# A change to a kernel

A Trainium2 kernel in raw Bass. Each change is traced through the code before it is run; then its result is given, and at the end why.

## The inputs

From the reference program:

~~~python
kernel_name = 'mk_xattn_ffn_d2_seqx_r8_6f5bc6'
~~~

The reference program's inputs, by name, type and shape:

~~~text
x: float32 [4, 256, 256]
ctx_2048: float32 [4, 512, 256]
mask_BxS2_ik0: int32 [4, 512]
L0_xattn_Wq: float32 [256, 256]
L0_xattn_bq: float32 [256]
L0_xattn_Wk: float32 [256, 256]
L0_xattn_bk: float32 [256]
L0_xattn_Wv: float32 [256, 256]
L0_xattn_bv: float32 [256]
L0_xattn_Wo: float32 [256, 256]
L0_xattn_bo: float32 [256]
L0_xattn_ln_gamma: float32 [256]
L0_xattn_ln_beta: float32 [256]
L0_xattn_residual_scale: float32 []
L0_ffn_w_router: float32 [8, 256]
L0_ffn_wg: float32 [8, 640, 256]
L0_ffn_wu: float32 [8, 640, 256]
L0_ffn_wd: float32 [8, 256, 640]
L0_ffn_sg: float32 [2, 640, 256]
L0_ffn_su: float32 [2, 640, 256]
L0_ffn_sd: float32 [2, 256, 640]
L1_xattn_Wq: float32 [256, 256]
L1_xattn_bq: float32 [256]
L1_xattn_Wkv: float32 [256, 512]
L1_xattn_bkv: float32 [512]
L1_xattn_Wp: float32 [256, 256]
L1_xattn_bp: float32 [256]
L1_ffn_Wr: float32 [256, 8]
L1_ffn_Wg: float32 [8, 256, 176]
L1_ffn_Wu: float32 [8, 256, 176]
L1_ffn_Wd: float32 [8, 176, 256]
L1_ffn_Sg: float32 [256, 704]
L1_ffn_Su: float32 [256, 704]
L1_ffn_Sd: float32 [704, 256]
L1_ffn_Wsg: float32 [256, 1]
~~~

## The kernel

This version passes the check below. Parts that the changes do not touch are left out, as marked.

~~~python
import math
from contextlib import ExitStack
import concourse.bass as bass
from concourse import mybir
F32 = mybir.dt.float32
F32R = mybir.dt.float32r
BF16 = mybir.dt.bfloat16
F16 = mybir.dt.float16
I32 = mybir.dt.int32
ALU = mybir.AluOpType
ACT = mybir.ActivationFunctionType
AX = mybir.AxisListType
P = 128
BATCH, SEQ, KEYS, D = 4, 256, 512, 256
# ... lines 15 to 17 left out
KT = KEYS // P
# ... lines 19 to 35 left out
        self.ring, self.ahead, self.before, self.after = ring, ahead, before, after
        self.reach, self.last = ring // steps, NE + before + after - 1
# ... lines 38 to 84 left out
    last = None
# ... lines 86 to 112 left out
def norm_block(nc, sh, sem, tag, router, experts, dram):
    with ExitStack() as ctx:
        def sb(name, shape, dt=F32):
            return ctx.enter_context(nc.sbuf_tensor(f"{name}_{tag}", shape, dt))
# ... lines 117 to 255 left out
def attention0_block(nc, sh, dram, sem):
# ... lines 257 to 262 left out
    with ExitStack() as ctx:
        def sb(name, shape, dt=F32):
            return ctx.enter_context(nc.sbuf_tensor(name, shape, dt))
# ... lines 266 to 278 left out
        values = sb("values", [P, KT, H, ROW])
        exp_max_now = sb("exp_max_now", [P, KT])
        probs = [sb(f"probs{i}", [P, 4, W]) for i in range(KT)]
# ... lines 282 to 286 left out
        ctx_in, ctx_hi_done, ctx_split, clip_turn = sem("ctx_in"), sem("ctx_hi_done"), sem("ctx_split"), sem("clip_turn")
# ... lines 288 to 293 left out
        with nc.Block() as block:
            @block.sync
            def _(sp):
                sp.dma_start(sh.x[:, :, :], dram["x"]).then_inc(x_in, 16)
                sp.dma_start(weights_raw[:, 0:CUT], dram["weights"][:, 0:CUT]).then_inc(w0_in, 16)
                sp.dma_start(ctx_raw[:, :, :], dram["ctx"][0]).then_inc(ctx_in, 16)
# ... lines 300 to 321 left out
                def load_ctx(batch):
                    sp.wait_ge(ctx_split, batch)
                    sp.dma_start(ctx_raw[:, :, :], dram["ctx"][batch % BATCH]).then_inc(ctx_in, 16)
# ... lines 325 to 334 left out
                sp.wait_ge(ctx_in, 16 * (BATCH + 2))
            @block.gpsimd
            def _(pool):
# ... lines 338 to 366 left out
                with pool.Fori(0, BATCH) as b:
                    pool.wait_ge(clip_done, 4 * QUADS * b + 2)
                    pool.sem_inc(clip_turn, 1)
                    pool.tensor_copy(exp_max_now[:, :], sh.exp_max[:, bass.ds(b * KT, KT), 0]).then_inc(max_set, 1)
                    pool.wait_ge(max_set, b + 1)
                    for g in range(QUADS):
                        group = QUADS * b + g
                        for i in range(KT):
# ... lines 375 to 382 left out
            def _(pe):
# ... lines 384 to 390 left out
                def fill_values(pair):
                    for kt in range(2 * pair, 2 * pair + 2):
                        rows = slice(kt * P, (kt + 1) * P)
                        last = three_pass(
                            pe, proj[0][:, kt % 2 * D:(kt % 2 + 1) * D],
# ... lines 396 to 404 left out
                def weigh(group, quad, i):
                    pe.wait_ge(clip_done, 4 * group + i + 3)
                    for h in range(4):
                        last = pe.matmul(out[quad % 2][h * ROW:(h + 1) * ROW, 0:W],
                                         values[:, i, quad * 4 + h, :],
                                         probs[i][:, h, :], start=i == 0, stop=i == KT - 1, skip_group_check=True)
# ... lines 411 to 423 left out
                pe.wait_ge(ctx_split, 1)
# ... lines 425 to 435 left out
                with pe.Fori(0, BATCH) as b:
                    for g in range(QUADS):
                        group, n = QUADS * b + g, 2 * b + g // 2 + 2
                        batch = (b + 1) % BATCH
                        for i in range(3):
                            pe.wait_ge(exp_done, 4 * group + i + 2)
                            scores(g, i + 1)
                            if g % 2 == 1 and i == 0:
# ... lines 444 to 449 left out
                                if g == 1:
                                    pe.wait_ge(ctx_split, b + 2)
# ... lines 452 to 478 left out
            def _(act):
# ... lines 480 to 502 left out
                with act.Fori(0, BATCH) as b:
                    for g in range(QUADS):
                        group, par = QUADS * b + g, g % 2
                        for i in range(KT):
# ... lines 507 to 517 left out
            def _(dve):
# ... lines 519 to 541 left out
                def split(n):
                    dve.tensor_copy(ctx_hi[:, :, :], ctx_raw[:, :, :]).then_inc(ctx_hi_done, 1)
                    dve.wait_ge(ctx_hi_done, n + 1)
                    dve.tensor_tensor(ctx_lo[:, :, :], ctx_raw[:, :, :], ctx_hi[:, :, :].bitcast(F32),
                                      ALU.subtract).then_inc(ctx_split, 1)
# ... lines 547 to 555 left out
                dve.wait_ge(ctx_in, 16)
# ... lines 557 to 583 left out
                with dve.Fori(0, BATCH) as b:
                    for g in range(QUADS):
# ... lines 586 to 590 left out
                        if g == 0:
                            take_values(1, 2 * b + 2)
                            dve.wait_ge(ctx_in, 16 * b + 32)
# ... lines 594 to 599 left out
def project_block(nc, sh, sem, tag, name):
    with ExitStack() as ctx:
        def sb(n, shape, dt=F32):
            return ctx.enter_context(nc.sbuf_tensor(f"{n}_{tag}", shape, dt))
# ... lines 604 to 676 left out
class Experts:
    def __init__(self, nc, ctx, sem, ffn):
        w, S, tag = ffn.width, ffn.ring, ffn.name
        def sb(n, shape, dt=F32):
            return ctx.enter_context(nc.sbuf_tensor(f"{n}_{tag}", shape, dt))
# ... lines 682 to 711 left out
def experts_block(nc, sh, dram, sem, own, out=None, ctx_early=None):
# ... lines 713 to 725 left out
    with ExitStack() as ctx:
        def sb(n, shape, dt=F32):
            return ctx.enter_context(nc.sbuf_tensor(f"{n}_{tag}", shape, dt))
# ... lines 729 to 758 left out
        def nth(step, it=0):
# ... lines 760 to 1004 left out
                    hidden(u, u, max(u - 1, 0))
                    for step in range(L):
                        if u == UA - 2 * (L - step) + 1:
                            low(step, (KA + step) % S)
                    if u == UA - 2:
                        rows_low(0, 0)
                for half in range(2):
                    add(half, UA - 1 + half)
                dve.wait_ge(added, NT)
                dve.sem_inc(y_read, 2)
                with dve.Fori(0, TILES // G) as it:
                    for l in range(GK):
                        v, tile, s = it * GK + l, it * G + l // K, (KA + l + L) % S
                        dve.wait_ge(silu_done, v + UA + 1)
                        dve.tensor_tensor(third(hid, l), third(silu, l), pair[l % 3][0:w, TILE:2 * TILE],
                                          ALU.mult).then_inc(mul_done, 1)
                        rows_hidden_low(l - 1, v + UA - 1)
                        low(v + L, s)
                        if l % K == TURN:
                            rows_low(l // K + 1, tile + 1)
                rows_hidden_low(V - 1, UA + V - 1)
                dve.wait_ge(hid_ready, HA + V)
                for u in range(UB):
                    hidden(u, UA + V + u, DA + V + max(u - 1, 0))
                    step = V + u // 2 + L
                    if u % 2 == 0 and step < V + KB:
                        low(step, (KA + step) % S)
                    if UB - 5 <= u < UB - 1 and not out:
                        mix(u - UB + 5)
                if out:
                    mix(0)
                    mix(1)
                dve.wait_ge(mixed, 4 * TQ if out else 8 * TQ)
                add(0, DA + V + UB - 1)
                add(1, DA + V + UB)
                dve.wait_ge(added, 2 * NT)
                if out:
                    mix(2)
                    mix(3)
                    dve.wait_ge(mixed, 8 * TQ)
def keys_queries1_block(nc, sh, dram, sem):
    KH = KT * H
    TH = NT * H
    TB = H // 4
    STEPS = 11
    TURNS = BATCH * 2 * TB
    QTURNS = TH // 16
    with ExitStack() as ctx:
        def sb(n, shape, dt=F32):
            return ctx.enter_context(nc.sbuf_tensor(f"{n}_k1", shape, dt))
        ctx_hi, ctx_lo = sb("ctx_hi", [P, C, KEYS], F32R), sb("ctx_lo", [P, C, KEYS], F32R)
        ctx_raw = [sh.heads[:, b * NT // 2:(b + 1) * NT // 2, :].rearrange("p t d -> p (t d)").rearrange(
            "p (c n) -> p c n", c=C) for b in range(2)]
        room = sh.q_stack[:, :, :].rearrange("p a n -> p (a n)").bitcast(F32).rearrange("p (i n) -> p i n", i=4)
        keys, scaled, parts = (room[:, i, :].rearrange("p (h d) -> p h d", d=HD) for i in range(1, 4))
        stage, stage_int = sh.q_stage[:, 0:KH, :, :], sh.q_stage[:, KH:2 * KH, :, :]
        scale, inverse, rest = sb("scale", [P, KH]), sb("inverse", [P, KH]), sb("rest", [P, KH])
        values = sh.values
        ones, bias_parts = sb("ones", [2, P], F32R), sb("bias_parts", [2, 3 * D], F32R)
        bias = sh.rows[0:2, ROWS["bq1"]:ROWS["bq1"] + 3 * D]
        queries = sh.heads[:, :, :].rearrange("p t (h d) -> p (t h) d", h=H)
        q_inverse = sb("q_inverse", [P, TH])
        q_ints = sh.q_stack[:, :, :].rearrange("p a (h x d) -> p (a h) x d", h=2, x=4)
        stats, aggr = sb("stats", [P, NT, 6]), sb("aggr", [P, NT, 2])
        rstd, xn, minus_mean = sb("rstd", [P, NT]), sh.values[:, NK - NT:NK, :], sb("minus_mean", [P, NT])
        kv = ctx.enter_context(nc.psum_tensor("kv", [P, KT, 2 * D], F32))
        turn = [ctx.enter_context(nc.psum_tensor(f"turn{i}_k1", [P, 8 * P], BF16)) for i in range(2)]
        xt_banks = [ctx.enter_context(nc.psum_tensor(f"xt_bank{n}_k1", [P, 512], F32)) for n in range(2)]
        xt_banks += [tile[:, :].bitcast(F32) for tile in turn]
        kv_keys = kv[:, :, 0:D].rearrange("p k (h d) -> p k h d", d=HD)
        q_bank = kv[:, :, :].rearrange("p k (h d) -> p (k h) d", d=HD)
        ctx_in, ctx_hi_done, ctx_split = sh.ctx_in, sem("ctx_hi_k1"), sem("ctx_split_k1")
        kv_done, kv_read, dve_step = sem("kv_done"), sem("kv_read"), sem("dve_step_k1")
        ints_ready, ints_staged, stage_set = sem("ints_ready_k1"), sem("ints_staged_k1"), sem("stage_set")
        stage_done, turned, stacked = sem("stage_done_k1"), sem("turned_k1"), sem("stacked_k1")
        inverse_ready, parts_set, bias_set, mean_ready = (
            sem("inverse_ready"), sem("parts_set"), sem("bias_set"), sh.mean_ready)
        q_done, q_read, staged, v_most_ready, v_scale_step = (
            sem(n) for n in ("q_done", "q_read", "staged_q1", "v_most_ready", "v_scale_step"))
        with nc.Block() as block:
# ... lines 1085 to 1091 stand in the diff
                def thrice(tile):
                    return tile[:, :].unsqueeze(2).to_broadcast([P, KH, 3])
                def inverse_parts(batch):
                    pool.wait_ge(inverse_ready, batch + 1)
                    pool.wait_ge(turned, batch * 2 * TB + 1)
                    pool.tensor_copy(stage_int[:, :, 3, 0:3], thrice(inverse)).then_inc(parts_set, 1)
                    pool.wait_ge(parts_set, 4 * batch + 5)
                    pool.tensor_tensor(rest[:, :], inverse[:, :], stage_int[:, :, 3, 0], ALU.subtract).then_inc(parts_set, 1)
                    pool.wait_ge(parts_set, 4 * batch + 6)
                    pool.tensor_copy(stage_int[:, :, 3, 3:6], thrice(rest)).then_inc(parts_set, 1)
                    pool.wait_ge(parts_set, 4 * batch + 7)
                    pool.tensor_tensor(stage_int[:, :, 3, 6:9], thrice(rest), stage_int[:, :, 3, 3:6],
                                       ALU.subtract).then_inc(parts_set, 1)
                pool.sem_inc(parts_set, 4)
                pool.memset(stage[:, :, 3, :], 0.0).then_inc(stage_set, 1)
                pool.memset(stage_int[:, :, 3, :], 0.0).then_inc(stage_set, 1)
                pool.wait_ge(stage_set, 2)
                for batch in range(1, BATCH):
                    pool.wait_ge(ctx_in, 16 * batch + 16)
                    pool.wait_ge(kv_done, KT * batch + 1)
                    pool.tensor_scalar(ctx_hi[:, :, :], ctx_raw[batch % 2], 1.0, 0.0, ALU.mult,
                                       ALU.add).then_inc(ctx_hi_done, 1)
                    pool.wait_ge(ctx_hi_done, batch + C)
                    pool.tensor_tensor(ctx_lo[:, :, :], ctx_raw[batch % 2], ctx_hi[:, :, :].bitcast(F32),
                                       ALU.subtract).then_inc(ctx_split, 1)
                    if batch == 1:
                        pool.memset(sh.v_int[:, :, :, HD:], 0.0).then_inc(stage_set, 1)
                    inverse_parts(batch - 1)
                inverse_parts(BATCH - 1)
                pool.wait_ge(stage_done, BATCH)
                pool.wait_ge(ints_staged, BATCH + 1)
                pool.memset(q_ints[:, :, 3, :], 0.0).then_inc(stage_set, 1)
                pool.wait_ge(v_most_ready, 1)
                pool.partition_all_reduce(sh.v_scale[:, :], sh.v_inverse[:, :], P, bass.bass_isa.ReduceOp.max).then_inc(
                    v_scale_step, 1)
                pool.wait_ge(v_scale_step, 1)
                pool.tensor_scalar(sh.v_scale[:, :], sh.v_scale[:, :], 1.0 / 127.0, 1e-8, ALU.mult,
                                   ALU.max).then_inc(v_scale_step, 1)
                pool.wait_ge(turned, TURNS + 1)
                pool.memset(sh.q_stage[:, :, 3, :], 0.0).then_inc(stage_set, 1)
                pool.wait_ge(stage_set, 5)
                pool.wait_ge(v_scale_step, 2)
            @block.tensor
            def _(pe):
                pe.sem_inc(kv_done, 1)
                pe.sem_inc(turned, 1)
                def add_bias(out, lo, hi, start=True, stop=False):
                    return pe.matmul(out, ones[:, :], bias_parts[:, lo:hi], start=start, stop=stop, skip_group_check=True)
                def project(batch):
                    first = isinstance(batch, int)
                    pe.wait_ge(ctx_split, batch + 1)
                    pe.wait_ge(kv_read, 2 * batch + 2)
                    if not first:
                        for kt in range(KT):
                            add_bias(kv[:, kt, :], D, 3 * D)
                    for kt in range(KT):
# ... lines 1148 to 1159 stand in the diff
                        add_bias(kv[:, t // 2, (t % 2) * D:(t % 2 + 1) * D], 0, D, t % 2 == 0)
                    for t in range(NT):
                        cols, out = slice(t * P, (t + 1) * P), kv[:, t // 2, (t % 2) * D:(t % 2 + 1) * D]
                        last = three_pass(pe, out, lambda c: (sh.xt_hi[:, c, cols], sh.xt_lo[:, c, cols]),
                                          lambda c: weight(sh, "q1", c), start=False, stop=True, check=False)
                        if t % 4 == 3:
                            last.then_inc(q_done, 1)
                def turn_keys(b):
                    pe.wait_ge(sh.lo_ready, 4 * 2 * C)
                    pe.wait_ge(stage_done, b + 1)
                    pe.wait_ge(ints_staged, b + 2)
                    pe.wait_ge(parts_set, 4 * b + 8)
                    for n in range(2 * TB):
                        pe.wait_ge(stacked, b * 2 * TB + n + 1)
                        for j in range(2 * KT):
                            hp, kt = 2 * (n % TB) + j // KT, j % KT
                            at = kt * H + 2 * hp
                            last = pe.transpose(turn[n % 2][:, j * P:(j + 1) * P],
                                                (stage, stage_int)[n // TB][:, at:at + 2, :, :].rearrange("p h a d -> p (h a d)"),
                                                sh.ident_bf[:, :])
                        last.then_inc(turned, 1)
                project(0)
                transpose_split_pe(pe, sh, 3, xn, xt_banks)
                with pe.Fori(0, BATCH - 1) as b:
                    project(b + 1)
                    turn_keys(b)
                project_queries()
                turn_keys(BATCH - 1)
                pe.wait_ge(stage_set, 4)
                for n in range(QTURNS):
                    pe.wait_ge(staged, n // (QTURNS // 2) + 1)
                    pe.wait_ge(stacked, TURNS + n + 1)
                    for j in range(8):
                        pair = 8 * n + j
                        last = pe.transpose(turn[n % 2][:, j * P:(j + 1) * P],
                                            q_ints[:, 2 * pair:2 * pair + 2, :, :].rearrange("p h a d -> p (h a d)"),
                                            sh.ident_bf[:, :])
                    last.then_inc(turned, 1)
            @block.scalar
            def _(act):
                act.wait_ge(ctx_in, 16)
                for c in range(C):
                    act.activation(ctx_hi[:, c, :], ctx_raw[0][:, c, :], ACT.Copy).then_inc(ctx_hi_done, 1)
                act.activation(ones[:, :], sh.ident[0:2, :], ACT.Copy, bias=1.0, scale=0.0).then_inc(bias_set, 1)
                act.activation(bias_parts[:, :], bias, ACT.Copy).then_inc(bias_set, 1)
                norm_act(act, sh, 3, rstd)
                act.wait_ge(mean_ready, 3)
                for t in range(NT):
                    act.activation(xn[:, t, :], sh.x[:, t, :], ACT.Identity, scale=rstd[:, t:t + 1],
                                   bias=minus_mean[:, t:t + 1]).then_inc(sh.xn_ready, 1)
                    if t == 0:
                        act.wait_ge(bias_set, 3)
                        act.activation(bias_parts[0:1, :], bias[0:1, :], ACT.Copy).then_inc(bias_set, 1)
                transpose_split_act(act, sh, 3, xt_banks)
                act.sem_inc(stacked, 2)
                with act.Fori(0, BATCH) as b:
                    act.wait_ge(ints_ready, b + 1)
                    act.wait_ge(turned, b * 2 * TB + 1)
                    act.activation(stage_int[:, :, 0:3, :], scaled[:, :, :].unsqueeze(2).to_broadcast([P, KH, 3, HD]),
                                   ACT.Copy).then_inc(ints_staged, 1)
                    for n in range(2 * TB):
                        act.wait_ge(turned, b * 2 * TB + n + 2)
                        pair = 2 * (n % TB)
                        act.activation((sh.k_stack, sh.ki_stack)[n // TB][:, pair:pair + 2, bass.ds(b * KEYS, KEYS)],
                                       turn[n % 2][:, :].rearrange("p (h k) -> p h k", h=2),
                                       ACT.Copy).then_inc(stacked, 1)
                act.wait_ge(ctx_split, BATCH)
                for n in range(QTURNS):
                    act.wait_ge(turned, TURNS + n + 2)
                    act.activation(sh.q_stack[:, 8 * n:8 * n + 8, :], turn[n % 2][:, :].rearrange("p (h k) -> p h k", h=8),
                                   ACT.Copy).then_inc(stacked, 1)
                act.wait_ge(stacked, 2 + TURNS + QTURNS)
            @block.vector
            def _(dve):
                def over(tile):
                    return tile[:, :].unsqueeze(2).to_broadcast([P, KH, HD])
                def by_tile(tile):
                    return tile.rearrange("p (k h) d -> p k h d", k=KT)
                step = Chain(dve, sh)
                dve.sem_inc(ints_staged, 1)
# ... lines 1240 to 1243 left out
                last.then_inc(ctx_split, 1)
# ... lines 1245 to 1247 left out
                dve.wait_ge(bias_set, 2)
                dve.tensor_tensor(bias_parts[:, :], bias, bias_parts[:, :].bitcast(F32), ALU.subtract).then_inc(bias_set, 1)
                def make_keys(b):
# ... lines 1251 to 1257 left out
                    for half in range(2):
                        own = slice(half * KT // 2, (half + 1) * KT // 2)
                        dve.wait_ge(kv_done, b * KT + half * KT // 2 + KT // 2 + 1)
                        key_step(dve.tensor_reduce(scale[:, :].rearrange("p (k h) -> p k h", k=KT)[:, own, :],
# ... lines 1262 to 1267 left out
                    own = values[:, b * KT:(b + 1) * KT, :] if isinstance(b, int) else values[:, bass.ds(b * KT, KT), :]
                    dve.tensor_copy(own, kv[:, :, D:2 * D]).then_inc(kv_read, 1)
# ... lines 1270 to 1272 left out
                    own = sh.k_scale[:, b * KT:(b + 1) * KT, :] if isinstance(b, int) else sh.k_scale[:, bass.ds(b * KT, KT), :]
                    key_step(dve.tensor_copy(own, scale[:, :].rearrange("p (k h) -> p k h", k=KT)))
# ... lines 1275 to 1289 left out
                dve.wait_ge(ctx_split, BATCH)
# ... lines 1291 to 1313 left out
def attention1_block(nc, sh, sem):
# ... lines 1315 to 1323 left out
    with ExitStack() as ctx:
        def sb(n, shape, dt=F32):
            return ctx.enter_context(nc.sbuf_tensor(f"{n}_a1", shape, dt))
# ... lines 1327 to 1365 left out
        with nc.Block() as block:
            @block.tensor
            def _(pe):
                def look_scores(n, heads):
                    (p, half), fill = pair_half(n // UNITS), ("look", n)
                    t, kc = half * HALF + n % UNITS // KT, n % KT
# ... lines 1372 to 1409 left out
                def sums(first, part):
                    group = first // CHUNKS
                    pe.wait_ge(exp_done, 2 * first + 4)
                    if first % CHUNKS == 0 and part == 0 and group:
                        pe.wait_ge(out_taken, group)
                    for i in range(2):
                        for h in range(2):
                            rows = slice((2 * i + h) * ROW, (2 * i + h + 1) * ROW)
                            last = pe.matmul(out[rows, part * 256:(part + 1) * 256], sum_col[:, :],
                                             exps[(first + i) % EXPS][:, h, part * 256:(part + 1) * 256],
                                             start=first % CHUNKS == 0 and part == 0, stop=False, skip_group_check=True)
                    last.then_inc(sums_done, 1)
                def weigh(first):
                    group, c = first // CHUNKS, first % CHUNKS
                    pe.wait_ge(round_done, first + 2)
                    for shifted in (True, False) if c % 8 == 6 else (True,):
                        for i in range(2):
                            for h in range(2):
# ... lines 1428 to 1430 left out
                                last = pe.matmul(out[rows, :],
                                                 sh.v_int[:, c + i, head, :] if shifted else v_sums[:, c // 8, i, head, :],
                                                 rounded[(first + i) % ROUNDED][:, h, :] if shifted else back[:, :],
# ... lines 1434 to 1468 left out
            def _(pool):
# ... lines 1470 to 1504 left out
                for i in range(KT):
# ... lines 1506 to 1508 left out
                pool.wait_ge(v_ready, KT)
# ... lines 1510 to 1533 left out
            def _(act):
                act.wait_ge(init, 5)
                for i in range(KT):
# ... lines 1537 to 1560 left out
            def _(dve):
                def reduce(n):
                    at = place["look", n]
                    dve.wait_ge(look_done, at + 1)
                    dve.tensor_reduce(most[n // UNITS % 2][:, n % UNITS // KT, :, n % KT], look[bank_of["look", n]][:, :, :], AX.X,
# ... lines 1566 to 1604 left out
def build_program(nc, dram, out):
    with ExitStack() as ctx:
        def sb(name, shape, dt=F32):
            return ctx.enter_context(nc.sbuf_tensor(name, shape, dt))
        def sem(name):
            return ctx.enter_context(nc.semaphore(name))
# ... lines 1611 to 1616 left out
        sh.mean_ready, sh.ctx_in = sem("mean_ready"), sem("ctx_in_k1")
# ... lines 1618 to 1630 left out
        with ExitStack() as first:
            w0_hi = first.enter_context(nc.sbuf_tensor("w0_hi", [P, CUT], F32R))
            w0_lo = first.enter_context(nc.sbuf_tensor("w0_lo", [P, CUT], F32R))
# ... lines 1634 to 1636 left out
            experts = Experts(nc, first, sem, FFN0)
            norm_block(nc, sh, sem, "n1", "r0", experts, dram)
            experts_block(nc, sh, dram, sem, experts, ctx_early=sh.ctx_in)
        with ExitStack() as second:
            def sb2(name, shape, dt=F32):
                return second.enter_context(nc.sbuf_tensor(name, shape, dt))
# ... lines 1643 to 1707 left out
~~~

## The check

Each version is built for the chip and then run in the instruction-level simulator with its race detector on. The run must end, and the outputs must be finite and agree with the reference within bounds. A version can fail by a data race, a semaphore race, a deadlock, NaN or inf, wrong values, a read of memory that it has not written, or a refusal by the build. The simulator fills memory that was never written with NaN and refuses most reads of bytes that still belong to an earlier tile.

## Change 1, to the kernel above

~~~diff
--- before.py
+++ after.py
@@ -1085,7 +1085,7 @@
             @block.sync
             def _(sp):
                 for b in range(2, BATCH):
-                    sp.wait_ge(ctx_split, b)
+                    sp.wait_ge(ctx_split, b - 1)
                     sp.dma_start(ctx_raw[b % 2], dram["ctx"][b]).then_inc(ctx_in, 16)
             @block.gpsimd
             def _(pool):
@@ -1148,12 +1148,11 @@
                         rows = slice(kt * P, (kt + 1) * P)
                         last = three_pass(pe, kv[:, kt, :], lambda c: (ctx_hi[:, c, rows], ctx_lo[:, c, rows]),
                                           lambda c: weight(sh, "kv1", c), start=first, stop=not first, check=False)
-                        if not first:
-                            last.then_inc(kv_done, 1)
-                    if first:
-                        pe.wait_ge(bias_set, 4)
-                        for kt in range(KT):
-                            add_bias(kv[:, kt, :], D, 3 * D, start=False, stop=True).then_inc(kv_done, 1)
+                        if first and kt == 0:
+                            pe.wait_ge(bias_set, 4)
+                        if first:
+                            last = add_bias(kv[:, kt, :], D, 3 * D, start=False, stop=True)
+                        last.then_inc(kv_done, 1)
                 def project_queries():
                     pe.wait_ge(kv_read, 2 * BATCH + 2)
                     for t in range(NT):
~~~

### Trace

1. The diff, hunk by hunk.
 - Hunk 1, `@block.sync`: the wait ahead of each context load falls from `ctx_split >= b` to `ctx_split >= b - 1`, for b = 2 and 3. Touched: `ctx_raw[b % 2]` (halves of `sh.heads`), `dram["ctx"]`, semaphores `ctx_split` and `ctx_in`.
 - Hunk 2, `project`: for batch 0 the bias matmul and its `kv_done` increment move into the `kt` loop, and `bias_set >= 4` is waited on once, after the kt = 0 products. Touched: PSUM `kv`, `bias_parts`, `ones`, `kv_done`, `bias_set`.

2. Is the old content of the load's target fully read? The load for b = 2 writes `ctx_raw[0]`, which held batch 0. `ctx_split` reaches 1 through `last.then_inc(ctx_split, 1)` on the vector engine; the lines just ahead of it are left out, but it signals the low part of batch 0, and pool takes over from batch 1. The load for b = 3 writes `ctx_raw[1]`, which held batch 1. Pool reads that half in its `tensor_scalar` into `ctx_hi`, waits `ctx_hi_done >= 1 + C`, reads it again in the subtraction, and that subtraction raises `ctx_split` to 2. The new threshold for b = 3 is 2, so both reads have completed. The write-after-read on the buffer itself is covered by b - 1, since the halves alternate.

3. What else did the old threshold order? Pool consumes loads by `pool.wait_ge(ctx_in, 16 * batch + 16)`: 32 for batch 1, 48 for batch 2, 64 for batch 3. All loads count on the one semaphore `ctx_in`. Under the old wait, b = 3 needed `ctx_split >= 3`, the split of batch 2, which sits behind `ctx_in >= 48`. Thus load 2 had landed before load 3 was issued. Likewise b = 2 needed the split of batch 1, behind `ctx_in >= 32`. At most one of the block's own loads was in flight.

4. The new chain with numbers. The b = 2 load is issued when `ctx_split` is 1. The b = 3 load is issued when `ctx_split` is 2. Value 2 comes from pool's batch 1 split, whose waits are `ctx_in >= 32`, `kv_done >= KT + 1 = 5` and `ctx_hi_done >= 1 + C`. Does any of these require load 2 to be complete? `ctx_in >= 32` is the count before load 2 contributes. `kv_done >= 5` is batch 0's projection, which reads `ctx_hi` and `ctx_lo` from batch 0. `ctx_hi_done` is pool's own conversion of batch 1. None depends on load 2, and the sync loop has no wait on `ctx_in` between the two issues.

5. Can the increments mix? Load 2 should take `ctx_in` from 32 to 48 and load 3 from 48 to 64. With both outstanding, the sixteen units of each are independent. The Trainium skill's page on DMA states that completion is not FIFO per issuing engine and that, with two DMAs in flight on one semaphore, early engine completions of the later one can fill the count. So pool's `ctx_in >= 48` for batch 2 can be met by, for example, 10 units of load 2 and 6 of load 3. Pool would then read `ctx_raw[0]` while some of load 2 is still landing. Being on the same sync queue does not order the increments of these two loads.

6. Is there a second guard on pool's batch 2 read? Before it pool waits `kv_done >= 2 * KT + 1 = 9`, meaning batch 1's projection has finished. That again is unrelated to load 2. It makes the overlap shorter in time, but it orders nothing. Earlier, the same weakness touches `ctx_in >= 32`: load 2 may now be issued before pool has passed that wait. Whether load 1 can still be outstanding there depends on the early loads in `experts_block`, which are left out, so the finding rests on loads 2 and 3.

7. Hunk 2: accumulation. `kv` is [P, KT, 2 * D] in F32, 512 words per kt, so each kt owns one 2 KiB bank. For batch 0 `three_pass(..., start=True, stop=False)` opens the bank and the bias adds with `start=False`. Interleaving by kt mixes no two groups in a bank. For later batches the bias still opens all banks first and `last` is the final product, as before.

8. Hunk 2: counts and hang. `kv_done` starts at 1 and gains one per kt, reaching 5 after batch 0. The vector engine's waits are 3 and 5; at 3, banks 0 and 1 are finished, and it reads those while TensorE writes banks 2 and 3, so no bank conflict arises. `bias_set` reaches 4 from two scalar activations, the vector subtraction after `bias_set >= 2`, and the scalar copy after `bias_set >= 3`. The printed producers need no `kv_done`, and the old code also withheld every `kv_done` until `bias_set >= 4`, so moving the wait earlier in TensorE's stream adds no cycle visible here. Matmuls complete in program order, so an increment on the bias matmul covers the kt products before it.

9. Weighing. Hunk 2 closes. Hunk 1 keeps the buffer reuse safe but drops the serialisation of two loads that share `ctx_in`. A stale read in `ctx_raw[0]` is the possible consequence; the wait on 48, reachable by increments of two unordered loads, is the fault itself and holds however the schedule falls. The forecast is a semaphore race on `ctx_in`, with a data race on `ctx_raw` as the next candidate.

Verdict before the run: it fails with a semaphore race (chance of passing: 13 in 100).

### Result

The version failed with a semaphore race.

~~~text
SemaphoreRace: Pool (I-3770) waits for semaphore $115 ctx_in_k1 >= 48, which can be met by SP (I-3745) (incremented it to 48) and also by SP (I-3747) (incremented it to 64): on hardware the wait may pass after either.
~~~

## Trying a fix

Steps 4 and 5 found it: I-3745 is the load for b = 2, I-3747 the one for b = 3, and Pool's wait for 48 can count either. `ctx_split >= b - 1` set it off; issue needs the previous load's full count, `ctx_in >= 16 * b`.

~~~diff
--- before.py
+++ after.py
@@ -1087,4 +1087,5 @@
                 for b in range(2, BATCH):
                     sp.wait_ge(ctx_split, b - 1)
+                    sp.wait_ge(ctx_in, 16 * b)
                     sp.dma_start(ctx_raw[b % 2], dram["ctx"][b]).then_inc(ctx_in, 16)
             @block.gpsimd
~~~

Load 3's increments now follow all those that 48 counts, and load 2's follow those that 32 counts, so Pool's waits are unambiguous. Each new wait needs only loads already issued, so no cycle arises. The early issue stays. What remains open is whether `ctx_split >= 1` covers every read of `ctx_raw[0]`, since that split is left out, and whether the earlier `kv_done` increments hide a second fault; both look sound. Chance of passing: 88 in 100.

The patched version passed the check.

The run confirms that the added wait clears the semaphore race, in the simulator and not on a chip. It cures the fault and keeps the lowered thresholds on `ctx_split`; given up is the overlap of the two loads. For b = 2 the lines that issue the loads which 32 counts are left out. That 32 is reached without load 2 follows from the version before the change: there load 2 waited for `ctx_split >= 2`, the split of batch 1, and Pool makes that split only after its own wait for `ctx_in >= 32`. Hunk 2 passed only together with the repaired hunk 1, so no run tested it alone.

## Why change 1 failed

A `wait_ge` for a count is safe from a later increment if that increment is ordered after the wait, or after the increments that the wait counted. The second order is the one restored here. Before the change, `sp.wait_ge(ctx_split, b)` gave the first for b = 3. The Trainium skill's DMA page reports stale reads on trn2 when two DMAs in flight share a semaphore; this kernel was not run on one.

The trace in hindsight. The forecast was right. Step 5 decided it, with steps 3 and 4 supplying the order that was lost; these three hold.

Step 2 rested partly on left-out lines before `last.then_inc(ctx_split, 1)`, and step 6 left the early context loads open. The run of the change names only the wait at 48. The patched version passed with the lowered thresholds in place, so the simulator found no fault in the buffer reuse of step 2, nor in hunk 2 beside it.

To carry over. When a wait before a DMA is loosened, check not only that its target buffer is free but also whether the old wait kept an earlier DMA on the same completion semaphore from being in flight with it, where some wait counts only the earlier one.
